# A change to a kernel

A Trainium2 kernel in raw Bass. Each change is traced through the code before it is run; then its result is given, and at the end why.

## The inputs

From the reference program:

~~~python
kernel_name = 'mk_seq_preln_d1_jaxref_r4_7b5705'
_drawn_inputs = setup_inputs
def setup_inputs(seed: int=0):
    np.random.seed(seed)
    _w = jnp.asarray
    def _L0_attn_setup():
        import jax, jax.numpy as jnp
        import numpy as np
        D_MODEL = 512
        N_HEADS = 32
        N_KV_HEADS = 8
        D_K = D_MODEL // N_HEADS
        REPS = N_HEADS // N_KV_HEADS
        B, S = (2, 512)
        key = jax.random.key(seed)
        ks = jax.random.split(key, 6)
        sd = 1.0 / np.sqrt(D_MODEL)
        return {'x': jax.random.normal(ks[0], (B, S, D_MODEL), jnp.float32), 'Wq': jax.random.normal(ks[1], (D_MODEL, N_HEADS * D_K), jnp.float32) * sd, 'bq': jnp.zeros((N_HEADS * D_K,), jnp.float32), 'Wk': jax.random.normal(ks[2], (D_MODEL, N_KV_HEADS * D_K), jnp.float32) * sd, 'bk': jnp.zeros((N_KV_HEADS * D_K,), jnp.float32), 'Wv': jax.random.normal(ks[3], (D_MODEL, N_KV_HEADS * D_K), jnp.float32) * sd, 'bv': jnp.zeros((N_KV_HEADS * D_K,), jnp.float32), 'Wo': jax.random.normal(ks[4], (N_HEADS * D_K, D_MODEL), jnp.float32) * sd, 'bo': jnp.zeros((D_MODEL,), jnp.float32)}
    _L0_attn_in = _L0_attn_setup()
    def _L0_ffn_setup():
        import jax, jax.numpy as jnp
        import numpy as np
        NUM_EXPERTS_PER_TOK = 2
        key = jax.random.key(seed)
        k1, k2, k3, k4 = jax.random.split(key, 4)
        B, S, D, O, E = (4, 512, 512, 512, 8)
        x = jax.random.normal(k1, (B, S, D), dtype=jnp.float32)
        gate_w = jax.random.normal(k2, (E, D), dtype=jnp.float32) * (1.0 / np.sqrt(D))
        expert_w = jax.random.normal(k3, (E, O, D), dtype=jnp.float32) * (1.0 / np.sqrt(D))
        expert_b = jax.random.normal(k4, (E, O), dtype=jnp.float32) * 0.01
        return {'x': x, 'gate_w': gate_w, 'expert_w': expert_w, 'expert_b': expert_b}
    _L0_ffn_in = _L0_ffn_setup()
    _d = {'L0_attn_x': _L0_attn_in['x'], 'L0_attn_Wq': _L0_attn_in['Wq'], 'L0_attn_bq': _L0_attn_in['bq'], 'L0_attn_Wk': _L0_attn_in['Wk'], 'L0_attn_bk': _L0_attn_in['bk'], 'L0_attn_Wv': _L0_attn_in['Wv'], 'L0_attn_bv': _L0_attn_in['bv'], 'L0_attn_Wo': _L0_attn_in['Wo'], 'L0_attn_bo': _L0_attn_in['bo'], 'L0_ffn_gate_w': _L0_ffn_in['gate_w'], 'L0_ffn_expert_w': _L0_ffn_in['expert_w'], 'L0_ffn_expert_b': _L0_ffn_in['expert_b']}
    _x0 = _d['L0_attn_x']
    _d['L0_attn_x'] = jax.random.normal(jax.random.fold_in(jax.random.key(seed), 1), (1, 2048, 512), dtype=_x0.dtype)
    del _x0
    return _d
def setup_inputs(seed=0):
    import zlib
    import numpy as np
    out = dict(_drawn_inputs(seed))
    spreads = {'L0_attn_bq': (0.0, 0.312),
     'L0_attn_bk': (0.0, 0.8),
     'L0_attn_bv': (0.0, 0.1),
     'L0_attn_bo': (0.0, 0.1)}
    factors = {'L0_ffn_expert_b': 8.0}
    for name, (base, spread) in spreads.items():
        noise = np.random.default_rng([zlib.crc32(name.encode()), seed]).standard_normal(out[name].shape)
        drawn = base * np.exp(spread * noise) if base else spread * noise
        out[name] = jnp.asarray(drawn.astype(out[name].dtype))
    for name, factor in factors.items():
        out[name] = (out[name] * factor).astype(out[name].dtype)
    return out
~~~

## The kernel

This version passes the check below. Parts that the changes do not touch are left out, as marked.

~~~python
from contextlib import ExitStack
import concourse.bass as bass
from concourse import mybir
ALU = mybir.AluOpType
ACT = mybir.ActivationFunctionType
AX = mybir.AxisListType
F32 = mybir.dt.float32
BF16 = mybir.dt.bfloat16
U32 = mybir.dt.uint32
F32R = mybir.dt.float32r
P = 128
EPS = 1e-5
def preln_attention_moe(nc, x, Wq, bq, Wk, bk, Wv, bv, Wo, bo, gate_w, expert_w, expert_b, out):
    _, T, D = x.shape
    E = gate_w.shape[1]
    KVD = Wk.shape[1]
    DK = 16
    G = KVD // DK
    REP = D // KVD
    KD = D // P
    CH = 512
    NC = T // CH
    TT = CH // P
    NKT = T // P
    NKC = T // CH
    N = G * NC
# ... lines 27 to 30 left out
    CROW = NTERM * DK
    SROW = CROW + 3
    SLOTS = 8
    LEAD = 2
    PRING = 16
# ... lines 36 to 42 left out
    NS = 2 * T // P + E - 1
    SR = 4
    slots_x = nc.dram_tensor("slots_x", [NS * P, D], F32).ap()
    slots_y = nc.dram_tensor("slots_y", [NS * P, D], F32).ap()
    q_parts = nc.dram_tensor("q_parts", [3, D, T], BF16).ap()
    k_parts = nc.dram_tensor("k_parts", [3, KVD, T], BF16).ap()
    heads_out = nc.dram_tensor("heads_out", [NC, P, TT, G + 1, REP * DK], F32).ap()
    x_t = x.rearrange("a (n p) d -> p (a n) d", p=P)
    out_t = out.rearrange("a (n p) d -> p (a n) d", p=P)
    with ExitStack() as ctx:
        def sb(name, shape, dt=F32):
            return ctx.enter_context(nc.sbuf_tensor(name, shape, dt))
        def sem(name):
            return ctx.enter_context(nc.semaphore(name))
# ... lines 57 to 64 stand in the diff
        bk_sb = sb("bk_sb", [P, 1])
        bo_sb = sb("bo_sb", [P, D])
        ones = sb("ones", [P, P])
        before = sb("before", [P, P])
# ... lines 69 to 72 left out
        slot_no = sb("slot_no", [1, NS, E])
# ... lines 74 to 77 left out
        mv2 = sb("mv2", [P, NKT, 2])
        std2 = sb("std2", [P, NKT])
        rstd2 = sb("rstd2", [P, NKT])
        eps_sb = sb("eps_sb", [P, 1])
# ... lines 82 to 95 left out
        def in_turn(*turns):
            made = []
            for turn in turns:
                with ExitStack() as stack:
                    made.append([stack.enter_context(nc.sbuf_tensor(name, shape, dt)) for name, shape, dt in turn])
            return made
        with nc.sbuf_tensor("we_raw", [P, E, KD, D], F32) as we_raw:
            pass
        we_lo = sb("we_lo", [P, E, KD, D], F32R)
        ((wo_raw, wo_hi), (wo_lo,), (xn2, logits, logits2, pick, first, second, chosen, top, g_exp, totals, counts,
# ... lines 106 to 108 left out
            [("xn2", [P, SR, D], F32),
# ... lines 110 to 123 left out
             ("expert_cmp", [1, NS, E], F32),
             ("expert_f", [1, NS], F32)])
        xs = sb("xs", [P, SR, D])
        ys = sb("ys", [P, SR, D])
        (arena_q, arena_k, arena_p, v_all), = in_turn(
            [("arena_q", [P, 8192], F32),
             ("arena_k", [P, 8192], F32),
# ... lines 131 to 139 stand in the diff
        qf = arena_k[:, 1792:4352].rearrange("p (u s) -> p u s", u=5)
        parts = arena_k[:, 4352:8192].bitcast(BF16).rearrange("p (u a s) -> p u a s", u=5, a=3)
        xn = arena_p[:, 0:2048].rearrange("p (n d) -> p n d", d=D)
        xT = arena_p[:, 2048:4096].rearrange("p (k s) -> p k s", k=KD)
        wq_sb = arena_p[:, 4096:6144].rearrange("p (k n) -> p k n", k=KD)
        wk_sb = arena_p[:, 6144:6656].rearrange("p (k n) -> p k n", k=KD)
        wv_sb = arena_p[:, 6656:7168].rearrange("p (k n) -> p k n", k=KD)
        bv_sb = arena_p[:, 7168:7680].rearrange("p (t n) -> p t n", t=TT)
        q_st = arena_q[:, :].bitcast(BF16).rearrange("p (c h s) -> p c h s", c=SLOTS, h=REP)
# ... lines 149 to 151 left out
        probs = arena_p[:, :].rearrange("p (r s) -> p r s", r=PRING)
        x_dma = [sem(f"x_dma{c}") for c in range(NC)]
# ... lines 154 to 179 left out
        pv_done = sem("pv_done")
# ... lines 181 to 193 left out
        onorm_ready = sem("onorm_ready")
        o_dma = sem("o_dma")
        at_dma = sem("at_dma")
        xr_dma = sem("xr_dma")
        xb_ready = sem("xb_ready")
        wo_split = sem("wo_split")
        we_split = sem("we_split")
        wlo_ready = sem("wlo_ready")
        elo_ready = sem("elo_ready")
        at_full = sem("at_full")
        at_hi = sem("at_hi")
        at_evac = sem("at_evac")
        wo_full = sem("wo_full")
        x2_ready = sem("x2_ready")
# ... lines 208 to 213 stand in the diff
        xt_evac = sem("xt_evac")
        gl_full = sem("gl_full")
        step_g = sem("step_g")
        gd_ready = sem("gd_ready")
# ... lines 218 to 230 left out
        bias_done = sem("bias_done")
        xs_dma = [sem(f"xs_dma{b}") for b in range(SR)]
        y_full = sem("y_full")
        y_evac = sem("y_evac")
# ... lines 235 to 237 left out
        sum2 = sem("sum2")
        out_dma = sem("out_dma")
        sp_passed = sem("sp_passed")
        dve_passed = sem("dve_passed")
        def ring_bank(entry):
            return SBANKS[RING.index(entry) % len(SBANKS)]
        B_OUT, B_MAX = ring_bank(("outputs", 0)), ring_bank(("maxima", 0))
        block = ctx.enter_context(nc.Block())
        @block.gpsimd
        def _(pool):
            pool.memset(ident[:, :], 0.0).then_inc(pool_step, 1)
# ... lines 249 to 269 left out
            pool.dma_start(wg_sb[:, :, :], gate_w.rearrange("(k p) n -> p k n", p=P)).then_inc(wc_dma, 16)
# ... lines 271 to 274 left out
            pool.wait_ge(zero_dma, 16 * NS)
# ... lines 276 to 282 left out
            pool.wait_ge(parts_stored, 1 + 16 * 5 * NC)
# ... lines 284 to 286 left out
            pool.wait_ge(v_evac, 1 + NC)
            with pool.Fori(0, G) as g:
                pool.wait_ge(pv_done, PRING // REP + NKT * NC * g)
                pool.tensor_copy(v_cur[:, :, 0:DK], v_all[:, :, bass.ds(g * DK, DK)]).then_inc(v_ready, 1)
            pool.wait_ge(wc_dma, 16 * (4 + E))
            pool.wait_ge(s_full, UNITS * N)
            for c in range(NC):
                pool.dma_start(x2_all[:, c * TT:(c + 1) * TT, :], x_t[:, c * TT:(c + 1) * TT, :]).then_inc(xr_dma, 16)
                pool.wait_ge(xr_dma, 16 * (c + 1))
                for t in range(TT):
                    tile = x2_all[:, c * TT + t, :]
# ... lines 298 to 310 stand in the diff
                    pool.indirect_dma_start(buf[:, n % SR, :], None, slots_y,
                                            bass.IndirectOffsetOnAxis(ap=slot_i[:, a, n:n + 1],
                                                                      axis=0)).then_inc(yt_dma[n % SR], 16)
        @block.sync
        def _(sp):
            for c in range(NC):
                if c == 1:
                    sp.wait_ge(x_dma[0], 16)
                    sp.sem_inc(x_ready, 1)
                sp.dma_start(x_all[:, c * TT:(c + 1) * TT, :], x_t[:, c * TT:(c + 1) * TT, :]).then_inc(x_dma[c], 16)
            for c in range(1, NC):
                sp.wait_ge(x_dma[c], 16)
                sp.sem_inc(x_ready, 1)
            def wait_first(s, value):
                sp.wait_ge(s, value)
                sp.sem_inc(sp_passed, 1)
            def store_parts(c, u):
                wait_first(parts_ready, 5 * c + u + 1)
                dst = k_parts if u == 0 else q_parts[:, (u - 1) * P:u * P, :]
# ... lines 330 to 334 left out
            def load_keys(groups, done):
                for t in range(NTERM):
                    src = k_parts[K_PART[t]].rearrange("(g d) s -> d g s", d=DK)
                    sp.dma_start(k_st[t * DK:(t + 1) * DK, groups, :], src[:, groups, :]).then_inc(done, 16)
            def load_queries(j):
                g, qc, slot = j // NC, j % NC, j % SLOTS
                for t in range(NTERM):
                    src = q_parts[Q_PART[t]].rearrange("(f d) s -> d f s", d=DK)
                    sp.dma_start(q_st[t * DK:(t + 1) * DK, bass.ds(slot, 1), :, :].squeeze(1),
                                 src[:, bass.ds(g * REP, REP), bass.ds(qc * CH, CH)]).then_inc(q_dma, 16)
                wait_first(q_dma, 16 * NTERM * (j + 1))
            def place_shift(j):
                wait_first(shift_ready, j + 1)
                for a in range(3):
                    dst = q_st[CROW + a:CROW + a + 1, bass.ds(j % SLOTS, 1), :, :].squeeze(1)
# ... lines 350 to 352 left out
            def store_heads(i):
                wait_first(onorm_ready, 1 + i + 1)
                slot = i + NC - 1
                dst = heads_out[bass.ds(slot % NC, 1)].squeeze(0)
                sp.dma_start(dst[:, :, bass.ds(slot // NC, 1), :].squeeze(2),
                             o_norm[:, :, :, :].rearrange("p t h d -> p t (h d)")).then_inc(o_dma, 16)
            store_parts(NC - 1, 0)
            sp.wait_ge(parts_stored, 1 + 16 * (5 * (NC - 1) + 1))
# ... lines 361 to 365 left out
            sp.wait_ge(parts_stored, 1 + 16 * 5 * NC)
# ... lines 367 to 375 left out
            with sp.Fori(N - SLOTS, N - 2) as i:
                store_heads(i)
                place_shift(i + 1)
            def load_heads(c):
                src = heads_out[bass.ds(c, 1)].squeeze(0)
                sp.dma_start(at[:, bass.ds((c + 1) % 2, 1), :, :].squeeze(1),
                             src[:, :, 1:G + 1, :].rearrange("p t g f -> p t (g f)")).then_inc(at_dma, 16)
            sp.wait_ge(o_dma, 1 + 16 * (N - 2))
            sp.wait_ge(v_ready, G)
# ... lines 385 to 395 stand in the diff
                load_heads(c)
            def load_slots(s, b):
                sp.dma_start(xs[:, b, :], slots_x[bass.ds(s * P, P), :]).then_inc(xs_dma[b], 16)
            def store_slots(s, b):
                wait_first(y_evac, SR + s + 1)
                sp.dma_start(slots_y[bass.ds(s * P, P), :], ys[:, b, :]).then_inc(ys_dma[b], 16)
            for b in range(SR):
                sp.wait_ge(sc_dma[b], 32 * (NKT // SR))
            for b in range(SR):
# ... lines 405 to 416 stand in the diff
                wait_first(sum2, SR + n + 1)
                sp.dma_start(out_t[:, bass.ds(n, 1), :], x2_all[:, bass.ds(n, 1), :]).then_inc(out_dma, 16)
            sp.wait_ge(out_dma, 16 * NKT)
        @block.scalar
        def _(act):
            for s, n in ((t_evac, 2), (proj_evac, 5), (p_ready, 3)):
                act.sem_inc(s, n)
# ... lines 424 to 431 left out
            def evacuate_transposes(n, dst, t):
                act.wait_ge(t_full, n + 1)
                act.activation(dst[:, :, t * P:(t + 1) * P],
                               bank[:, 6 + t % 2, :].rearrange("p (k s) -> p k s", k=KD),
                               ACT.Copy).then_inc(t_evac, 1)
            def deviation(c):
                act.wait_ge(mv_ready, c + 1)
                act.activation(std[:, :], mv[:, :, 1], ACT.Sqrt, bias=eps_sb[:, 0:1]).then_inc(std_ready, 1)
            def project_chunk(c, last):
# ... lines 441 to 443 left out
                if not last:
                    deviation(c + 1)
                act.wait_ge(parts_stored, 1 + 16 * 5 * c)
                for u in range(5):
                    act.wait_ge(proj_full, 5 * c + u + 1)
                    bias = bk_sb[:, 0:1] if u == 0 else bq_sb[:, u - 1:u]
                    act.activation(qf[:, u, :], bank[:, u, :], ACT.Identity, bias=bias).then_inc(proj_evac, 1)
                    act.wait_ge(proj_evac, 5 + 5 * c + u + 1)
                    act.activation(parts[:, u, 0, :], qf[:, u, :], ACT.Copy).then_inc(hi_ready, 1)
            deviation(0)
            with act.Fori(0, NC - 1) as c:
                project_chunk(c, False)
# ... lines 456 to 462 stand in the diff
                act.activation(o_acc[:, :], bank[:, 6, :], ACT.Copy).then_inc(o_ready, 1)
            with act.Fori(0, N) as i:
                for u in range(UNITS):
# ... lines 466 to 468 left out
                    if u % REP == 0:
                        act.wait_ge(pv_done, NKT * i + u // REP + 1)
                    act.activation(probs[:, u % PRING, :], bank[:, ring_bank(("score", u)), :],
                                   ACT.Exp, scale=SCALE).then_inc(p_ready, 1)
# ... lines 473 to 496 stand in the diff
            def output_evac(s, b):
# ... lines 498 to 517 stand in the diff
            for s in range(NS // SR * SR, NS):
                slot_step(s, s % SR)
        @block.tensor
        def _(pe):
            pe.wait_ge(ident_ready, 1)
            pe.wait_ge(consts, 4)
            def transpose_tile(n, src, ready, t):
                pe.wait_ge(ready, n[0])
                pe.wait_ge(t_evac, n[1])
                for k in range(KD):
                    mm = pe.transpose(bank[:, 6 + t % 2, k * P:(k + 1) * P], src[:, t, k * P:(k + 1) * P], ident[:, :])
                mm.then_inc(t_full, 1)
            with pe.Fori(0, NC) as c:
# ... lines 531 to 534 left out
                for u in range(5):
                    pe.wait_ge(proj_evac, 5 * c + u + 1)
                    for k in range(KD):
                        w = wk_sb[:, k, :] if u == 0 else wq_sb[:, k, (u - 1) * P:u * P]
                        mm = pe.matmul(bank[:, u, :], w, xT[:, k, :], start=(k == 0), stop=(k == KD - 1))
                    mm.then_inc(proj_full, 1)
                pe.wait_ge(v_evac, c + 1)
                for t in range(TT):
                    for k in range(KD):
                        mm = pe.matmul(bank[:, 5, t * KVD:(t + 1) * KVD], xT[:, k, t * P:(t + 1) * P],
                                       wv_sb[:, k, :], start=(k == 0), stop=(k == KD - 1))
                mm.then_inc(v_full, 1)
            def max_unit(j, m):
                h, qt, half = m // (2 * TT), m // 2 % TT, m % 2
                pe.wait_ge(m_done, MUNITS * j + m + 1)
                qo = (j % SLOTS) * (REP * CH) + h * CH + qt * P
                for q in range(2):
                    mm = pe.matmul(bank[:, 2 + 2 * (m % 2) + q, :], q_flat[0:CROW, bass.ds(qo, P)],
                                   k_flat[0:CROW, bass.ds((j // NC) * T + (2 * half + q) * CH, CH)],
                                   start=True, stop=True)
                mm.then_inc(m_full, 1)
            def max_transpose(j):
                pe.wait_ge(maxq_ready, j + 1)
                pe.transpose(bank[0:REP * TT, B_MAX, 0:P], max_q[:, :], ident[:, :]).then_inc(mT_full, 1)
            def ring_bank_free(i, entry):
# ... lines 560 to 565 left out
                elif kind == "outputs":
                    pe.wait_ge(onorm_ready, 2 + i)
                else:
                    pe.wait_ge(neg_ready, min(i, N - 2) + 3 if isinstance(i, int) else i + 3)
            def score_unit(i, u):
# ... lines 571 to 573 left out
                pe.matmul(bank[:, ring_bank(("score", u)), :], k_flat[0:SROW, bass.ds((i // NC) * T + kt * P, P)],
                          q_flat[0:SROW, bass.ds(qo, CH)], start=True, stop=True).then_inc(s_full, 1)
            def value_product(i, kt):
                pe.wait_ge(p_ready, len(SBANKS) + UNITS * i + REP * (kt + 1))
                for h in range(REP):
                    mm = pe.matmul(bank[32 * h:32 * h + 32, 6, :], v_cur[:, kt, :],
                                   probs[:, (REP * kt + h) % PRING, :],
                                   start=(kt == 0), stop=(kt == NKT - 1))
                mm.then_inc(pv_done, 1)
            def output_transpose(i):
                pe.wait_ge(o_ready, i + 1)
                if isinstance(i, int) and i == N:
                    pe.wait_ge(p_ready, len(SBANKS) + UNITS * N)
                else:
                    ring_bank_free(i, ("outputs", 0))
                for t in range(TT):
                    mm = pe.transpose(bank[:, B_OUT, t * P:(t + 1) * P], o_acc[:, t * P:(t + 1) * P], ident[:, :])
                mm.then_inc(oT_full, 1)
            pe.wait_ge(proj_evac, 5 + 5 * NC)
            pe.wait_ge(v_evac, 1 + NC)
# ... lines 594 to 603 left out
            def attention_step(i, kt, with_max, with_shift):
# ... lines 605 to 609 left out
                if kt >= 1:
                    if kt == 1:
                        pe.wait_ge(v_ready, i // NC + 1)
# ... lines 613 to 636 left out
            other_steps(N - LEAD - 1, True, True)
            for i in range(N - LEAD, N):
                first_step(i, False)
                other_steps(i, False, i < N - 1)
            value_product(N - 1, NKT - 1)
            output_transpose(N)
            def product(out_, lhs, rhs, first=True, last=True):
                terms = [(lhs[0], rhs[0]), (lhs[1], rhs[0]), (lhs[0], rhs[1])]
                for q, (a, w) in enumerate(terms):
                    for k in range(KD):
                        mm = pe.matmul(out_, a(k), w(k), start=(q == 0 and k == 0), stop=(q == 2 and k == KD - 1))
                return mm
# ... lines 649 to 676 stand in the diff
                    mm = pe.transpose(bank[:, 5 + b, k * P:(k + 1) * P], src[:, k * P:(k + 1) * P], ident[:, :])
# ... lines 678 to 695 stand in the diff
            pe.wait_ge(tot_ready, 1)
            pe.matmul(bank[:, 4, 0:P + E], before[:, :], chosen[:, :, :].rearrange("p n e -> p (n e)"),
                      start=True, stop=False)
            pe.matmul(bank[:, 4, 0:P + E], totals[:, :], before_tile[:, :, :].rearrange("p n e -> p (n e)"),
                      start=False, stop=True).then_inc(rank_full, 1)
            with pe.Fori(0, NKT // 2) as m:
                for b in range(2):
                    n = 2 * m + b
                    pe.wait_ge(gw_ready, n + 1)
                    pe.transpose(bank[:, 7, b * P:(b + 1) * P], g_pad[:, b, :], ident[:, :]).then_inc(gT_full, 1)
                    pe.wait_ge(gT_evac, n + 1)
                    pe.wait_ge(bias_done, n + 1)
# ... lines 708 to 719 stand in the diff
                         lambda k: we_lo[:, bass.ds(expert, 1), k, :].squeeze(1)]).then_inc(y_full, 1)
            pe.wait_ge(elo_ready, E)
            pe.wait_ge(expert_ready, 1)
            pe.wait_ge(bias_done, 2 + NKT)
            transpose_slots(0, 0)
            with pe.Fori(0, NS // SR) as m:
                for b in range(SR):
                    slot_step(m * SR + b, b)
            for s in range(NS // SR * SR, NS):
                slot_step(s, s % SR)
        @block.vector
# ... lines 731 to 737 stand in the diff
            dve.memset(v_cur[:, :, DK:2 * DK], 1.0).then_inc(consts, 1)
            dve.memset(g_pad[:, :, :], 0.0).then_inc(consts, 1)
            dve.memset(be_sb[:, :], 0.0).then_inc(consts, 1)
            dve.wait_ge(ident_ready, 1)
            dve.reduce_sum(gates[:, 0, :], ident[:, :].rearrange("p (n e) -> p e n", e=E), AX.X).then_inc(consts, 1)
            dve.wait_ge(consts, 5)
            dve.tensor_copy(before_tile[:, :, :], gates[:, 0:1, :].to_broadcast([P, NKT + 1, E])).then_inc(eye_ready, 1)
            def chain(s, base):
                n = [0]
                def link(ins):
# ... lines 748 to 750 left out
                    dve.sem_inc(dve_passed, 1)
                return link
            STEPS_N, STEPS_S = TT * 2 + 1, 5 * 2
            def normalise_chunk(c):
# ... lines 755 to 760 left out
                dve.sem_inc(mv_ready, 1)
# ... lines 762 to 765 left out
                for t in range(TT):
                    dve.tensor_scalar(xn[:, t, :], x_all[:, bass.ds(c * TT + t, 1), :].squeeze(1), mv[:, t, 0:1],
                                      rstd[:, t:t + 1], ALU.subtract, ALU.mult).then_inc(xn_ready, 1)
            def split_chunk(c):
                link = chain(step_s, STEPS_S * c)
                for u in range(5):
                    dve.wait_ge(hi_ready, 5 * c + u + 1)
                    link(dve.tensor_tensor(qf[:, u, :], qf[:, u, :], parts[:, u, 0, :], ALU.subtract))
                    link(dve.tensor_copy(parts[:, u, 1, :], qf[:, u, :]))
                    dve.tensor_tensor(parts[:, u, 2, :], qf[:, u, :], parts[:, u, 1, :],
                                      ALU.subtract).then_inc(parts_ready, 1)
                dve.wait_ge(v_full, c + 1)
                dve.tensor_tensor(v_all[:, bass.ds(c * TT, TT), :], bank[:, 5, :].rearrange("p (t n) -> p t n", t=TT),
                                  bv_sb[:, :, :], ALU.add).then_inc(v_evac, 1)
            normalise_chunk(0)
            with dve.Fori(0, NC - 1) as c:
# ... lines 782 to 790 stand in the diff
                               AX.X).then_inc(m_done, 1)
            def combine_max(j):
                dve.wait_ge(m_done, 2 + MUNITS * (j + 1))
                dve.reduce_max(max_q[:, :], max_kc[:, :].rearrange("p (r c) -> p r c", c=2),
                               AX.X).then_inc(maxq_ready, 1)
            def make_shift(j, part):
                base = 3 * j
                if part == 0:
                    dve.wait_ge(mT_full, j + 1)
                    dve.wait_ge(shift_dma, 1 + 48 * j)
                    dve.tensor_scalar(negmax[:, :], bank[0:REP * TT, B_MAX, 0:P], -1.0, None,
                                      ALU.mult).then_inc(neg_ready, 1)
# ... lines 803 to 805 left out
                elif part == 2:
                    dve.wait_ge(step_m, base + 1)
                    dve.tensor_tensor(negmax[:, :], negmax[:, :], shift[:, 0, :], ALU.subtract).then_inc(step_m, 1)
# ... lines 809 to 811 left out
                else:
                    dve.wait_ge(step_m, base + 3)
                    dve.tensor_tensor(shift[:, 2, :], negmax[:, :], shift[:, 1, :],
                                      ALU.subtract).then_inc(shift_ready, 1)
            def normalise(i):
                dve.wait_ge(oT_full, i + 1)
                dve.wait_ge(o_dma, 1 + 16 * i)
                o = bank[:, B_OUT, :].rearrange("p (t h f) -> p t h f", t=TT, h=REP)
                dve.reciprocal(o_rec[:, :, :, :], o[:, :, :, DK:DK + 1]).then_inc(rec_ready, 1)
                dve.wait_ge(rec_ready, i + 1)
                dve.tensor_tensor(o_norm[:, :, :, :], o[:, :, :, 0:DK], o_rec[:, :, :, :].to_broadcast([P, TT, REP, DK]),
                                  ALU.mult).then_inc(onorm_ready, 1)
# ... lines 824 to 843 left out
                    dve.wait_ge(maxq_ready, i + LEAD + 1)
            with dve.Fori(0, N - LEAD) as i:
                round_(i, True, True)
# ... lines 847 to 862 stand in the diff
                    dve.sem_inc(dve_passed, 1)
# ... lines 864 to 875 stand in the diff
                    dve.wait_ge(x2_ready, 2 + TT * c + t + 1)
                    dve.sem_inc(dve_passed, 1)
                    dve.bn_stats(stats[:, t, :], tile).then_inc(step_c, 1)
                passed(2 * TT - 1)
                dve.bn_aggr(mv[:, TT - 1, :], stats[:, TT - 1, :]).then_inc(step_c, 1)
                passed(2 * TT)
                dve.tensor_copy(mv2[:, bass.ds(c * TT, TT), :], mv[:, :, :]).then_inc(step_c, 1)
# ... lines 883 to 894 stand in the diff
                                  ALU.subtract, ALU.mult).then_inc(xn2_ready, 1)
            def transposed_lo(q, b):
# ... lines 897 to 911 stand in the diff
            link(dve.memset(chosen[:, NKT:NKT + 1, :], 0.0))
            link(dve.tensor_copy(logits[:, :, :], bank[:, 7, 0:NKT * E].rearrange("p (n e) -> p n e", e=E)))
            def choose(src, a, mask):
                link(dve.reduce_max(top[:, 2 * a, :, :].squeeze(2), src[:, :, :], AX.X))
                link(dve.tensor_tensor(pick[:, :, :], src[:, :, :], top[:, 2 * a, :, :].to_broadcast(tok), ALU.is_equal))
                link(dve.tensor_tensor(pick[:, :, :], pick[:, :, :], rev[:, :, :], ALU.mult))
                link(dve.reduce_max(top[:, 2 * a + 1, :, :].squeeze(2), pick[:, :, :], AX.X))
# ... lines 919 to 921 left out
            link(dve.scalar_tensor_tensor(logits2[:, :, :], first[:, :, :], -3e38, logits[:, :, :], ALU.mult, ALU.add))
            choose(logits2, 1, second)
            dve.tensor_tensor(chosen[:, 0:NKT, :], first[:, :, :], second[:, :, :], ALU.add).then_inc(chosen_ready, 1)
            dve.tensor_tensor(g_exp[:, 0, :, :], top[:, 2, :, :], top[:, 0, :, :], ALU.subtract).then_inc(gd_ready, 1)
            dve.wait_ge(tot_full, 1)
            dve.tensor_copy(totals[:, :], bank[:, 4, 256:256 + P]).then_inc(tot_ready, 1)
# ... lines 928 to 952 left out
            link(dve.tensor_tensor(first[:, :, :], first[:, :, :], g_w[:, 0, :, :].to_broadcast(tok), ALU.mult))
            link(dve.tensor_tensor(second[:, :, :], second[:, :, :], g_w[:, 1, :, :].to_broadcast(tok), ALU.mult))
            link(dve.tensor_tensor(gates[:, :, :], first[:, :, :], second[:, :, :], ALU.add))
            def gate_columns(n, b):
                dve.tensor_copy(g_pad[:, b, 0:E], gates[:, bass.ds(n, 1), :].squeeze(1)).then_inc(gw_ready, 1)
            def add_bias(n, b):
                tile = x2_all[:, bass.ds(n, 1), :].squeeze(1)
                dve.wait_ge(bias_full, n + 1)
# ... lines 961 to 966 stand in the diff
                        dve.wait_ge(sc_dma[(n + 2) % SR], 32 * ((n + 2) // SR))
                        dve.sem_inc(dve_passed, 1)
                    normalise_tile(n + 2, (n + 2) % SR)
                add_bias(n, n % 2)
# ... lines 971 to 982 stand in the diff
                dve.scalar_tensor_tensor(x2_all[:, n, :], xs[:, n % SR, :], g_w[:, 0, n, :], x2_all[:, n, :],
                                         ALU.mult, ALU.add).then_inc(sum1, 1)
                dve.wait_ge(sum1, n + 1)
                dve.scalar_tensor_tensor(x2_all[:, n, :], ys[:, n % SR, :], g_w[:, 1, n, :], x2_all[:, n, :],
                                         ALU.mult, ALU.add).then_inc(sum2, 1)
# ... lines 988 to 1010 left out
~~~

## The check

Each version is built for the chip and then run in the instruction-level simulator with its race detector on. The run must end, and the outputs must be finite and agree with the reference within bounds. A version can fail by a data race, a semaphore race, a deadlock, NaN or inf, wrong values, a read of memory that it has not written, or a refusal by the build. The simulator fills memory that was never written with NaN and refuses most reads of bytes that still belong to an earlier tile.

## Change 1, to the kernel above

~~~diff
--- before.py
+++ after.py
@@ -57,8 +57,6 @@
         bank = ctx.enter_context(nc.psum_tensor("bank", [P, 8, CH], F32))
         v_cur = sb("v_cur", [P, NKT, 2 * DK])
         wg_sb = sb("wg_sb", [P, KD, E])
-        wg_hi = sb("wg_hi", [P, KD, E], F32R)
-        wg_lo = sb("wg_lo", [P, KD, E], F32R)
         be_sb = sb("be_sb", [P, D])
         ident = sb("ident", [P, P])
         bq_sb = sb("bq_sb", [P, KD])
@@ -131,9 +129,13 @@
              ("arena_p", [P, 8192], F32),
              ("v_all", [P, NKT, KVD], F32)])
         x2_all = sb("x2_all", [P, NKT, D])
-        EA = 6
-        (_, atT_hi, atT_lo, at), (we_hi, x2T_hi, x2T_lo) = in_turn(
-            [("we_hi_early", [P, EA, KD, D], F32R), ("atT_hi", [P, 2, KD, P], F32R), ("atT_lo", [P, 2, KD, P], F32R),
+        EA = 4
+        (_, xg, xgT, lgT, _, atT_hi, atT_lo, at), (we_hi, x2T_hi, x2T_lo) = in_turn(
+            [("we_hi_early", [P, EA, KD, D], F32R),
+             ("xg", [P, 2, D], F32), ("xgT", [P, 2, KD, P], F32),
+             ("lgT", [E, CH], F32),
+             ("spare", [P, 3 * D], F32),
+             ("atT_hi", [P, 2, KD, P], F32R), ("atT_lo", [P, 2, KD, P], F32R),
              ("at", [P, 2, TT, D], F32)],
             [("we_hi", [P, E, KD, D], F32R), ("x2T_hi", [P, 2, KD, P], F32R), ("x2T_lo", [P, 2, KD, P], F32R)])
         x_all = arena_q[:, 0:8192].rearrange("p (n d) -> p n d", d=D)
@@ -208,6 +210,11 @@
         step_c = sem("step_c")
         mv2_ready = sem("mv2_ready")
         std2_ready = sem("std2_ready")
+        xg_ready = sem("xg_ready")
+        gt_full = sem("gt_full")
+        gt_evac = sem("gt_evac")
+        lg_full = sem("lg_full")
+        lgT_ready = sem("lgT_ready")
         xn2_ready = sem("xn2_ready")
         xt_full = sem("xt_full")
         xt_hi = sem("xt_hi")
@@ -298,13 +305,13 @@
                     pool.tensor_tensor(tile, tile, bo_sb[:, :], ALU.add).then_inc(xb_ready, 1)
             pool.wait_ge(slots_ready, 1)
             for n in range(NKT):
-                pool.wait_ge(xn2_ready, NKT + n + 1)
+                pool.wait_ge(xn2_ready, n + 1)
                 for a in range(2):
                     pool.indirect_dma_start(slots_x, bass.IndirectOffsetOnAxis(ap=slot_i[:, a, n:n + 1], axis=0),
                                             xn2[:, n % SR, :], None).then_inc(sc_dma[n % SR], 16)
             for b in range(SR):
                 pool.wait_ge(ys_dma[b], 16 * (len(range(b, NS, SR)) + 1))
-            pool.wait_ge(xt_evac, 2 + NKT + NS)
+            pool.wait_ge(xt_evac, 2 + NS)
             for n in range(NKT):
                 pool.wait_ge(sum2, n + 1)
                 for a, buf in enumerate((xs, ys)):
@@ -385,11 +392,13 @@
             load_heads(0)
             store_heads(N - 2)
             place_shift(N - 1)
-            for i in (N - 1, N):
-                store_heads(i)
+            store_heads(N - 1)
+            sp.wait_ge(o_dma, 1 + 16 * N)
+            sp.wait_ge(at_dma, 16)
+            sp.wait_ge(pv_done, PRING // REP + NKT * N)
+            load_heads(1)
+            store_heads(N)
             sp.wait_ge(o_dma, 1 + 16 * (N + 1))
-            sp.wait_ge(at_dma, 16)
-            load_heads(1)
             with sp.Fori(2, NC) as c:
                 wait_first(at_full, TT * (c - 1))
                 wait_first(at_dma, 16 * c)
@@ -405,12 +414,12 @@
                 load_slots(b, b)
             with sp.Fori(0, (NS - SR) // SR) as m:
                 for b in range(SR):
-                    wait_first(xt_full, NKT + m * SR + b + 1)
+                    wait_first(xt_full, m * SR + b + 1)
                     load_slots((m + 1) * SR + b, b)
                     store_slots(m * SR + b, b)
             for s in range((NS - SR) // SR * SR, NS):
                 if s + SR < NS:
-                    sp.wait_ge(xt_full, NKT + s + 1)
+                    sp.wait_ge(xt_full, s + 1)
                     load_slots(s + SR, s % SR)
                 store_slots(s, s % SR)
             with sp.Fori(0, NKT) as n:
@@ -456,7 +465,6 @@
             project_chunk(NC - 1, True)
             act.wait_ge(wc_dma, 16 * (4 + E))
             act.activation(wo_hi[:, :, :], wo_raw[:, :, :], ACT.Copy).then_inc(wo_split, 1)
-            act.activation(wg_hi[:, :, :], wg_sb[:, :, :], ACT.Copy).then_inc(wo_split, 1)
             act.activation(exp_warm[:, :], eps_sb[:, :], ACT.Exp)
             def copy_outputs(i):
                 act.wait_ge(pv_done, PRING // REP + NKT * i)
@@ -473,24 +481,43 @@
             copy_outputs(N)
             def hi(dst, src):
                 return act.activation(dst, src, ACT.Copy)
-            def expert_hi(e, dst):
-                hi(dst, we_raw[:, bass.ds(e, 1), :, :].squeeze(1)).then_inc(we_split, 1)
-            def attention_hi(c):
-                for t in range(TT):
-                    act.wait_ge(at_full, TT * c + t + 1)
-                    hi(atT_hi[:, t % 2, :, :],
-                       bank[:, 2 + t % 2, :].rearrange("p (k s) -> p k s", k=KD)).then_inc(at_hi, 1)
+            def expert_hi(e):
+                hi(we_hi[:, bass.ds(e, 1), :, :].squeeze(1), we_raw[:, bass.ds(e, 1), :, :].squeeze(1)).then_inc(we_split, 1)
+            def attention_hi(n, t):
+                act.wait_ge(at_full, n + 1)
+                hi(atT_hi[:, t % 2, :, :], bank[:, 2 + t % 2, :].rearrange("p (k s) -> p k s", k=KD)).then_inc(at_hi, 1)
+            def gate_evac(g, t):
+                act.wait_ge(gt_full, g + 1)
+                act.activation(xgT[:, t % 2, :, :], bank[:, t % 2, :].rearrange("p (k s) -> p k s", k=KD),
+                               ACT.Copy).then_inc(gt_evac, 1)
+            def logits_evac(k):
+                act.wait_ge(lg_full, k + 1)
+                act.activation(lgT[:, :], bank[0:E, 6, :], ACT.Copy).then_inc(lgT_ready, 1)
+            def chunk(c, with_gate, last):
+                for t in range(TT):
+                    if not (last and t == TT - 1):
+                        attention_hi(TT * c + t + 1, t + 1)
+                    if with_gate:
+                        gate_evac(TT * (c - 1) + t, t)
+                        if t == 0 and not (isinstance(c, int) and c == 1):
+                            logits_evac(c - 2)
+                expert_hi(c)
+                act.wait_ge(mv2_ready, c + 1)
+                act.activation(std2[:, bass.ds(TT * c, TT)], mv2[:, bass.ds(TT * c, TT), 1],
+                               ACT.Sqrt, bias=eps_sb[:, 0:1]).then_inc(std2_ready, 1)
             act.wait_ge(pv_done, PRING // REP + NKT * N)
-            with act.Fori(0, NC - 1) as c:
-                attention_hi(c)
-                for q in range(2):
-                    expert_hi(2 * c + q, we_hi[:, bass.ds(2 * c + q, 1), :, :].squeeze(1))
-            attention_hi(NC - 1)
-            act.wait_ge(mv2_ready, NC)
-            act.activation(std2[:, :], mv2[:, :, 1], ACT.Sqrt, bias=eps_sb[:, 0:1]).then_inc(std2_ready, 1)
-            act.wait_ge(wo_full, NKT)
-            for e in range(EA, E):
-                hi(we_hi[:, e, :, :], we_raw[:, e, :, :]).then_inc(we_split, 1)
+            attention_hi(0, 0)
+            chunk(0, False, False)
+            chunk(1, True, False)
+            with act.Fori(2, NC - 1) as c:
+                chunk(c, True, False)
+            chunk(NC - 1, True, True)
+            for t in range(TT):
+                gate_evac(TT * (NC - 1) + t, t)
+                if t == 0:
+                    logits_evac(NC - 2)
+            logits_evac(NC - 1)
+            act.wait_ge(gl_full, 1)
             def transposed_hi(q, b):
                 act.wait_ge(xt_full, q + 1)
                 hi(x2T_hi[:, b, :, :], bank[:, 5 + b, :].rearrange("p (k s) -> p k s", k=KD)).then_inc(xt_hi, 1)
@@ -498,20 +525,19 @@
                 act.wait_ge(y_full, s + 1)
                 act.wait_ge(ys_dma[b], 16 * (s // SR + 1) if isinstance(s, int) else 16 * (s // SR) + 16)
                 act.activation(ys[:, b, :], bank[:, b, :], ACT.Copy).then_inc(y_evac, 1)
-            with act.Fori(0, NKT // 2) as m:
-                for b in range(2):
-                    transposed_hi(2 * m + b, b)
             act.wait_ge(gd_ready, 1)
             act.activation(g_exp[:, 1, :, :], g_exp[:, 0, :, :], ACT.Exp).then_inc(ge_ready, 1)
+            for e in range(EA, E):
+                expert_hi(e)
             with act.Fori(0, NKT // 2) as m:
                 for b in range(2):
                     act.wait_ge(gT_full, 2 * m + b + 1)
                     act.activation(g_padT[:, b, :], bank[:, 7, b * P:(b + 1) * P], ACT.Copy).then_inc(gT_evac, 1)
             def slot_step(s, b):
                 if not (isinstance(s, int) and s == NS - 1):
-                    transposed_hi(NKT + s + 1, (b + 1) % 2)
+                    transposed_hi(s + 1, (b + 1) % 2)
                 output_evac(s, b)
-            transposed_hi(NKT, 0)
+            transposed_hi(0, 0)
             with act.Fori(0, NS // SR) as m:
                 for b in range(SR):
                     slot_step(m * SR + b, b)
@@ -649,28 +675,61 @@
             pe.wait_ge(m_done, 2 + MUNITS * N)
             pe.wait_ge(o_ready, N + 1)
             pe.wait_ge(p_ready, len(SBANKS) + UNITS * N)
-            pe.wait_ge(wlo_ready, 2)
+            pe.wait_ge(wlo_ready, 1)
             def transpose_attention(n, t, half):
                 pe.wait_ge(at_evac, n + 1)
                 for k in range(KD):
                     mm = pe.transpose(bank[:, 2 + t % 2, k * P:(k + 1) * P], at[:, half, t, k * P:(k + 1) * P], ident[:, :])
                 mm.then_inc(at_full, 1)
-            def attention_chunk(c, half, last):
-                for t in range(TT):
-                    if t < TT - 1:
-                        transpose_attention(c * TT + t + 1, t + 1, half)
-                    elif not last:
-                        pe.wait_ge(at_dma, 16 * (c + 2))
-                        transpose_attention(c * TT + TT, 0, 1 - half)
-                    pe.wait_ge(at_evac, 2 + TT * c + t + 1)
-                    pe.wait_ge(x2_ready, TT * c + t + 1)
-                    product(bank[:, 4 + t % 2, :],
-                            [lambda k: atT_hi[:, t % 2, k, :], lambda k: atT_lo[:, t % 2, k, :]],
-                            [lambda k: wo_hi[:, k, :], lambda k: wo_lo[:, k, :]]).then_inc(wo_full, 1)
+            def gate_transpose(g):
+                pe.wait_ge(xg_ready, g + 1)
+                pe.wait_ge(gt_evac, g + 1)
+                for k in range(KD):
+                    mm = pe.transpose(bank[:, g % 2, k * P:(k + 1) * P], xg[:, g % 2, k * P:(k + 1) * P], ident[:, :])
+                mm.then_inc(gt_full, 1)
+            def gate_logits(g):
+                k, t = g // TT, g % TT
+                if t == 0 and k > 0:
+                    pe.wait_ge(lgT_ready, k)
+                pe.wait_ge(gt_evac, 2 + g + 1)
+                for d in range(KD):
+                    mm = pe.matmul(bank[0:E, 6, t * P:(t + 1) * P], wg_sb[:, d, :], xgT[:, g % 2, d, :],
+                                   start=(d == 0), stop=(d == KD - 1))
+                if t == TT - 1:
+                    mm.then_inc(lg_full, 1)
+            def logits_back(k):
+                pe.wait_ge(lgT_ready, k + 1)
+                for t in range(TT):
+                    n = k * TT + t
+                    mm = pe.transpose(bank[:, 7, n * E:(n + 1) * E], lgT[:, t * P:(t + 1) * P], ident[0:E, 0:E])
+                return mm
+            def attention_chunk(c, half):
+                for t in range(TT):
+                    n, g = c * TT + t, (c - 1) * TT + t
+                    if c < NC:
+                        if t < TT - 1:
+                            transpose_attention(n + 1, t + 1, half)
+                        elif c < NC - 1:
+                            pe.wait_ge(at_dma, 16 * (c + 2))
+                            transpose_attention(n + 1, 0, 1 - half)
+                        pe.wait_ge(at_evac, 2 + n + 1)
+                        pe.wait_ge(x2_ready, n + 1)
+                        product(bank[:, 4 + t % 2, :],
+                                [lambda k: atT_hi[:, t % 2, k, :], lambda k: atT_lo[:, t % 2, k, :]],
+                                [lambda k: wo_hi[:, k, :], lambda k: wo_lo[:, k, :]]).then_inc(wo_full, 1)
+                    if c >= 1:
+                        gate_transpose(g)
+                        if g >= 1:
+                            gate_logits(g - 1)
+                        if t == 2 and c >= 2:
+                            logits_back(c - 2)
+            pe.wait_ge(onorm_ready, N + 2)
             pe.wait_ge(at_dma, 16)
             transpose_attention(0, 0, 1)
-            for c in range(NC):
-                attention_chunk(c, (c + 1) % 2, c == NC - 1)
+            for c in range(NC + 1):
+                attention_chunk(c, (c + 1) % 2)
+            gate_logits(NKT - 1)
+            logits_back(NC - 1).then_inc(gl_full, 1)
             def transpose_x(q, b, src):
                 pe.wait_ge(xt_evac, q + 1)
                 for k in range(KD):
@@ -678,18 +737,6 @@
                 mm.then_inc(xt_full, 1)
             def halves(b):
                 return [lambda k: x2T_hi[:, b, k, :], lambda k: x2T_lo[:, b, k, :]]
-            pe.wait_ge(onorm_ready, N + 2)
-            pe.wait_ge(x2_ready, 2 + NKT)
-            pe.wait_ge(xn2_ready, 1)
-            transpose_x(0, 0, xn2[:, 0, :])
-            for n in range(NKT):
-                if n < NKT - 1:
-                    pe.wait_ge(xn2_ready, n + 2)
-                    transpose_x(n + 1, (n + 1) % 2, xn2[:, (n + 1) % SR, :])
-                pe.wait_ge(xt_evac, 2 + n + 1)
-                mm = product(bank[:, 7, n * E:(n + 1) * E], halves(n % 2),
-                             [lambda k: wg_hi[:, k, :], lambda k: wg_lo[:, k, :]])
-            mm.then_inc(gl_full, 1)
             pe.wait_ge(chosen_ready, 1)
             pe.matmul(bank[:, 4, 256:256 + P], chosen[:, 0:NKT, :].rearrange("p n e -> p (n e)"), ones[:, :],
                       start=True, stop=True).then_inc(tot_full, 1)
@@ -708,12 +755,12 @@
                     pe.matmul(bank[:, b, :], g_padT[:, b, :], be_sb[:, :], start=True, stop=True).then_inc(bias_full, 1)
             def transpose_slots(s, b):
                 pe.wait_ge(xs_dma[b], 16 * (s // SR + 1) if isinstance(s, int) else 16 * (s // SR) + 16)
-                transpose_x(NKT + s, b % 2, xs[:, b, :])
+                transpose_x(s, b % 2, xs[:, b, :])
             def slot_step(s, b):
                 expert = pe.value_load(expert_i[0:1, bass.ds(s, 1)], min_val=0, max_val=E - 1)
                 if not (isinstance(s, int) and s == NS - 1):
                     transpose_slots(s + 1, (b + 1) % SR)
-                pe.wait_ge(xt_evac, 2 + NKT + s + 1)
+                pe.wait_ge(xt_evac, 2 + s + 1)
                 pe.wait_ge(y_evac, s + 1)
                 product(bank[:, b, :], halves(b % 2),
                         [lambda k: we_hi[:, bass.ds(expert, 1), k, :].squeeze(1),
@@ -731,7 +778,7 @@
         def _(dve):
             for s, n in ((v_evac, 1), (parts_stored, 1), (pv_done, PRING // REP), (m_done, 2), (neg_ready, 1),
                          (shift_dma, 1), (onorm_ready, 1), (o_dma, 1), (x2_ready, 2),
-                         (at_evac, 2), (xt_evac, 2), (bias_done, 2), (y_evac, SR), (sum2, SR),
+                         (at_evac, 2), (gt_evac, 2), (xt_evac, 2), (bias_done, 2), (y_evac, SR), (sum2, SR),
                          *((ys_dma[b], 16) for b in range(SR))):
                 dve.sem_inc(s, n)
             dve.memset(eps_sb[:, :], EPS).then_inc(consts, 1)
@@ -782,9 +829,8 @@
                 normalise_chunk(c + 1)
                 split_chunk(c)
             split_chunk(NC - 1)
-            dve.wait_ge(wo_split, 2)
+            dve.wait_ge(wo_split, 1)
             dve.tensor_tensor(wo_lo[:, :, :], wo_raw[:, :, :], wo_hi[:, :, :], ALU.subtract).then_inc(wlo_ready, 1)
-            dve.tensor_tensor(wg_lo[:, :, :], wg_sb[:, :, :], wg_hi[:, :, :], ALU.subtract).then_inc(wlo_ready, 1)
             def reduce_unit(j, m):
                 dve.wait_ge(m_full, MUNITS * j + m + 1)
                 dve.reduce_max(max_kc[:, m:m + 1], bank[:, 2 + 2 * (m % 2):4 + 2 * (m % 2), :].rearrange("p a s -> p (a s)"),
@@ -847,16 +893,27 @@
             round_(N - 2, False, True)
             round_(N - 1, False, False)
             normalise(N)
-            def expert_lo(e, e_hi):
+            def expert_lo(e):
                 dve.wait_ge(we_split, e + 1)
-                dve.tensor_tensor(we_lo[:, bass.ds(e, 1), :, :].squeeze(1), we_raw[:, bass.ds(e, 1), :, :].squeeze(1), e_hi,
-                                  ALU.subtract).then_inc(elo_ready, 1)
+                dve.tensor_tensor(we_lo[:, bass.ds(e, 1), :, :].squeeze(1), we_raw[:, bass.ds(e, 1), :, :].squeeze(1),
+                                  we_hi[:, bass.ds(e, 1), :, :].squeeze(1), ALU.subtract).then_inc(elo_ready, 1)
             def attention_lo(n, t):
                 dve.wait_ge(at_hi, n + 1)
                 dve.tensor_tensor(atT_lo[:, t % 2, :, :], bank[:, 2 + t % 2, :].rearrange("p (k s) -> p k s", k=KD),
                                   atT_hi[:, t % 2, :, :], ALU.subtract).then_inc(at_evac, 1)
-            STEPS_C = TT * 2 + 1
-            def attention_chunk(c, last):
+            STEPS_C = TT * 2 + 2
+            def gate_tile(g, t):
+                dve.wait_ge(gt_evac, g + 1)
+                dve.sem_inc(dve_passed, 1)
+                dve.tensor_scalar(xg[:, t % 2, :], x2_all[:, bass.ds(g, 1), :].squeeze(1),
+                                  mv2[:, bass.ds(g, 1), 0], rstd2[:, bass.ds(g, 1)],
+                                  ALU.subtract, ALU.mult).then_inc(xg_ready, 1)
+            def deviations(c):
+                dve.wait_ge(std2_ready, c)
+                dve.reciprocal(rstd2[:, bass.ds(TT * (c - 1), TT)], std2[:, bass.ds(TT * (c - 1), TT)]).then_inc(step_c, 1)
+                dve.wait_ge(step_c, STEPS_C * c)
+                dve.sem_inc(dve_passed, 1)
+            def attention_chunk(c, with_gate, last):
                 base = STEPS_C * c
                 def passed(step):
                     dve.wait_ge(step_c, base + step)
@@ -864,12 +921,16 @@
                 for t in range(TT):
                     if not (last and t == TT - 1):
                         attention_lo(c * TT + t + 1, t + 1)
+                    if with_gate:
+                        if t == 0:
+                            deviations(c)
+                        gate_tile(TT * (c - 1) + t, t)
                     tile = x2_all[:, bass.ds(c * TT + t, 1), :].squeeze(1)
                     dve.wait_ge(wo_full, TT * c + t + 1)
                     dve.wait_ge(xb_ready, TT * c + t + 1)
                     dve.tensor_tensor(tile, bank[:, 4 + t % 2, :], tile, ALU.add).then_inc(x2_ready, 1)
                     if t == 0:
-                        expert_lo(c, we_hi[:, bass.ds(c, 1), :, :].squeeze(1))
+                        expert_lo(c)
                     else:
                         passed(2 * t - 1)
                         dve.bn_aggr(mv[:, t - 1, :], stats[:, t - 1, :]).then_inc(step_c, 1)
@@ -883,12 +944,13 @@
                 passed(2 * TT + 1)
                 dve.sem_inc(mv2_ready, 1)
             attention_lo(0, 0)
-            with dve.Fori(0, NC - 1) as c:
-                attention_chunk(c, False)
-            attention_chunk(NC - 1, True)
-            dve.wait_ge(std2_ready, 1)
-            dve.reciprocal(rstd2[:, :], std2[:, :]).then_inc(step_c, 1)
-            dve.wait_ge(step_c, STEPS_C * NC + 1)
+            attention_chunk(0, False, False)
+            with dve.Fori(1, NC - 1) as c:
+                attention_chunk(c, True, False)
+            attention_chunk(NC - 1, True, True)
+            deviations(NC)
+            for t in range(TT):
+                gate_tile(TT * (NC - 1) + t, t)
             def normalise_tile(n, b):
                 dve.tensor_scalar(xn2[:, b, :], x2_all[:, bass.ds(n, 1), :].squeeze(1),
                                   mv2[:, bass.ds(n, 1), 0], rstd2[:, bass.ds(n, 1)],
@@ -897,15 +959,6 @@
                 dve.wait_ge(xt_hi, q + 1)
                 dve.tensor_tensor(x2T_lo[:, b, :, :], bank[:, 5 + b, :].rearrange("p (k s) -> p k s", k=KD),
                                   x2T_hi[:, b, :, :], ALU.subtract).then_inc(xt_evac, 1)
-            for n in range(2):
-                normalise_tile(n, n)
-            with dve.Fori(0, NKT // SR) as m:
-                for b in range(SR):
-                    transposed_lo(SR * m + b, b % 2)
-                    if b < 2:
-                        normalise_tile(SR * m + b + 2, b + 2)
-                    else:
-                        normalise_tile((SR * m + b + 2) % NKT, b - 2)
             link = chain(step_g, 0)
             tok = [P, NKT, E]
             dve.wait_ge(gl_full, 1)
@@ -961,6 +1014,8 @@
                 dve.tensor_tensor(tile, bank[:, b, :], tile, ALU.add).then_inc(bias_done, 1)
             gate_columns(0, 0)
             gate_columns(1, 1)
+            for n in range(2):
+                normalise_tile(n, n)
             for n in range(NKT):
                 if n + 2 < NKT:
                     if n + 2 >= SR:
@@ -971,12 +1026,11 @@
                 if n + 2 < NKT:
                     gate_columns(n + 2, n % 2)
                 if n % 4 == 3:
-                    e = E // 2 + n // 4
-                    expert_lo(e, we_hi[:, e, :, :])
+                    expert_lo(EA + n // 4)
             with dve.Fori(0, (NS - 1) // 2) as m:
                 for b in range(2):
-                    transposed_lo(NKT + 2 * m + b, b)
-            transposed_lo(NKT + NS - 1, 0)
+                    transposed_lo(2 * m + b, b)
+            transposed_lo(NS - 1, 0)
             for n in range(NKT):
                 dve.wait_ge(yt_dma[n % SR], 32 * (n // SR + 1))
                 dve.wait_ge(bias_done, 2 + n + 1)
~~~

### Trace

1. Hunks in order, with T=2048, D=512, KD=4, TT=4, NC=4, NKT=16, N=32, E=8.
 - `wg_hi`, `wg_lo` are removed.
 - `EA` goes 6 to 4; `xg`, `xgT`, `lgT`, `spare` are added to the first turn.
 - New semaphores `xg_ready`, `gt_full`, `gt_evac`, `lg_full`, `lgT_ready`.
 - Pool: `xn2_ready` and `xt_evac` counts lose NKT.
 - Sync: `load_heads(1)` moves before `store_heads(N)`; `xt_full` counts lose NKT.
 - Scalar: no `wg_hi` copy; `chunk(c, ...)` replaces the attention loop, with gate evacuations (banks 0/1, 6) and one `expert_hi` per chunk, after the t loop; experts 4..7 move after the gate Exp.
 - Tensor: gate transposes (banks 0/1), logits (bank 6), logits back (bank 7) are woven into the attention chunks; the old `xn2` gate loop goes.
 - Vector: `gt_evac` is seeded with 2; `wo_split` waits 1; `gate_tile`, `deviations` added; `STEPS_C` is 10; the first `xn2` tiles are made later.

2. Layout. `x2_all` takes 32 KiB, the size and place of `arena_q`. `we_hi_early` is then 4·4·512·4 = 32 KiB, over `arena_k`. `xg` 4 KiB, `xgT` 4, `lgT` 2 and `spare` 6 fill 64–80 KiB. `atT_hi` is at 80–84, `atT_lo` at 84–88, `at` at 88–104. Before, 48 + 32 = 80 also put `atT_hi` at 80, so these addresses are unchanged. `at[:, 1]` lies on `v_all`, `at[:, 0]` on probs slots 12–15.

3. Does the earlier `load_heads(1)` read complete heads? `store_heads(i)` writes slot i+3: i=30 gives slot 33, chunk 1, group entry 8, the last for chunk 1. `sp.wait_ge(o_dma, 1 + 16 * N)` is 513, which is 32 stores, i=0..31. Chunk 1 is in DRAM. The write to `at[:, 0]` needs the probs reads finished: `sp.wait_ge(pv_done, PRING // REP + NKT * N)` is 4 + 512, every value product. `store_heads(N)` does not gate any of these, so no cycle arises on this queue: `normalise(N)` waits `o_dma` 513, which store 31 supplies.

4. `wo_split` and `wlo_ready`. One increment each now, waited as 1 on both the vector and tensor sides. The counts match.

5. The start of attention on the three engines. `at_evac` is seeded with 2 (`(at_evac, 2)`) and otherwise raised only by `attention_lo`. Tensor's `transpose_attention(n)` waits `at_evac` n+1, so it needs n−1 finished `attention_lo` calls. The product of tile n waits `2 + n + 1`, so it needs n+1 of them.

6. Tensor, chunk 0 by hand.
 - transpose 0: `at_evac` 1, free; `at_dma` 16.
 - t=0: transpose 1 (`at_evac` 2, free); product 0 waits 3, one lo.
 - t=1: transpose 2 (3, one lo); product 1 waits 4, two lo's.
 - t=2: transpose 3 (4, two lo's); product 2 waits 5, three lo's.
 - t=3: transpose 4 (`at_dma` 32, `at_evac` 5), raising `at_full` to 5.

7. Scalar, chunk 0. First `attention_hi(0, 0)`, then `chunk(0, False, False)`: t=0 gives `attention_hi(1, 1)`, waiting `at_full` 2; t=1 gives 2, waiting 3; t=2 gives 3, waiting 4; t=3 gives `attention_hi(TT * c + t + 1, t + 1)` = tile 4, waiting `at_full` 5. `last` is False, so tile 4 is not skipped. Only after that loop comes `expert_hi(c)`, at the indentation of the `for`, which raises `we_split` to 1.

8. Vector, chunk 0. `attention_lo(0, 0)` raises `at_evac` to 3. `attention_chunk(0, False, False)`, t=0: `attention_lo(1, 1)` raises it to 4. Then it waits `wo_full` 1 (product 0, which can run), adds into `x2_all`, and reaches `if t == 0: expert_lo(c)`, whose first line is `dve.wait_ge(we_split, e + 1)` = 1. `attention_lo(2, 2)` comes only at t=1, after this.

9. Question: can `we_split` reach 1 without `attention_lo(2)`? Scalar needs `at_full` 5 first. That is raised by transpose 4 on Tensor, which needs `at_evac` 5; product 2, earlier in Tensor's program, needs the same 5. The value stands at 4. The fifth count is `attention_lo(2)`, behind Vector's wait on `we_split`. The cycle is closed:
 - Vector waits `we_split` ≥ 1, from Scalar.
 - Scalar waits `at_full` ≥ 5, from Tensor.
 - Tensor waits `at_evac` ≥ 5, from Vector.

10. Is there another source? `we_split` is raised only inside `expert_hi`; the other calls, `for e in range(EA, E)`, come later on Scalar. `at_evac` has no other increment in the printed lines. The Trainium skill describes separate in-order instruction streams that meet only through semaphores, so no later Vector instruction can step ahead of the blocked one.

11. Does the same reading also hang the version before? There, Scalar's `attention_hi(c)` in chunk 0 covered tiles 0..3, the last waiting `at_full` 4. Transpose 3 needs `at_evac` 4, which `attention_lo(0)` and `attention_lo(1)` give before Vector reaches `expert_lo(0)`. So `expert_hi(0)` ran and the wait was met. The shift by one tile, hi for tile 4 ahead of `expert_hi(0)`, makes the difference.

12. Remaining places, briefly. The gate stage's operands look legal: `lgT` is [8, 512] with `ident[0:E, 0:E]`, the logits fill `bank[0:E, 6, ...]` in 128 columns, and Pool touches no PSUM. `STEPS_C` = 10 counts nine steps plus the reciprocal; for c=1 `step_c` 10 is 9 from chunk 0 plus that one. `xg` is first written in chunk 1, which is never reached. The slot counts lose NKT consistently on Pool, Sync, Scalar, Tensor and Vector.

13. Weighing. Nothing traced ahead of the attention output stage races or is refused, and the only moved access there, `load_heads(1)`, is closed by the `pv_done` and `o_dma` waits. The cycle of step 9 depends on fixed program order, not timing, so it should be met on every schedule in chunk 0. The forecast is a run that stops with Vector, Scalar and Tensor waiting on one another.

Verdict before the run: it deadlocks (chance of passing: 3 in 100).

### Result

The version deadlocked.

~~~text
DeadlockException: Deadlock detected!
simulate(): machine quiescent with 18 timeline(s) still parked — deadlock:
  core 0 I-1484: parked on SemWait { wait: SyncWait { sync_type: semaphore, id: 153, ant_name: Some("at_full"), wait_mode: sem_ge_imm, wait_value: Some(5), wait_reg: None }, receive_overhead_ns: 8 }
  core 0 I-175: parked on SemWait { wait: SyncWait { sync_type: semaphore, id: 178, ant_name: Some("slots_ready"), wait_mode: sem_ge_imm, wait_value: Some(1), wait_reg: None }, receive_overhead_ns: 8 }
  core 0 I-3642: parked on SemWait { wait: SyncWait { sync_type: semaphore, id: 155, ant_name: Some("at_evac"), wait_mode: sem_ge_imm, wait_value: Some(5), wait_reg: None }, receive_overhead_ns: 12 }
[cut]
~~~

## Trying a fix

Step 9 found it: I-1484 is Scalar's `at_full` 5, I-3642 Tensor's `at_evac` 5; Vector's `we_split` wait is not in the cut message. I-175 is Pool behind `slots_ready`. `expert_hi(c)` after the loop set it off; it must precede the last `attention_hi`, and t=0 matches `expert_lo(c)`.

~~~diff
--- before.py
+++ after.py
@@ -502,5 +502,6 @@
                         if t == 0 and not (isinstance(c, int) and c == 1):
                             logits_evac(c - 2)
-                expert_hi(c)
+                    if t == 0:
+                        expert_hi(c)
                 act.wait_ge(mv2_ready, c + 1)
                 act.activation(std2[:, bass.ds(TT * c, TT)], mv2[:, bass.ds(TT * c, TT), 1],
~~~

With `expert_hi(c)` at t=0, `we_split` reaches c+1 without needing `attention_lo` of tile 4c+2, so Vector proceeds. The gate evacuation and logits evacuation ahead of it need only `gate_tile` and Tensor work that precede `expert_lo(c)`. Each expert is still copied once, with no change in counts or space. The risk is the gate stage, never reached so far: its reused banks, `lgT`, and the left-out lines could hide a race. Chance of passing: 82 in 100.

The patched version passed the check.

The run confirms the whole kernel as patched in the simulator, including the gate stage and the earlier `load_heads(1)`; the patched version was not run on a chip. The patch cures the wait cycle. `expert_hi(c)` now stands ahead of three `attention_hi` calls in chunks 0 to 2 and of two in chunk 3. "it must precede the last `attention_hi`" is enough for chunk 0 alone: in chunks 1 to 3 it must also precede the `gate_evac` at t=1. Both hold only while `expert_lo(c)` stays at `t == 0`; moving that behind the t loop on Vector is another place to mend.

## Why change 1 failed

The rule comes from the code: in-order programs on three engines close a cycle when each waits for a count that another raises only after its own wait. Before the change, Scalar reached `expert_hi` without needing the next chunk's first tile, so no cycle formed. A chip would hang too; the Trainium skill's page on debugging hangs names an unsatisfiable set of dependencies and semaphore waits as a cause.

The trace in hindsight. The forecast was right. Step 9 decided it, on the counts of steps 6 to 8.

Step 10 is false in "the other calls, `for e in range(EA, E)`": `expert_hi` is also called from `chunk(1, ...)`, the `Fori(2, NC - 1)` loop and `chunk(NC - 1, ...)`. All come after chunk 0 on Scalar, so the cycle stands.

Step 12 did not follow the gate waits against `expert_hi` in chunks 1 to 3. A second cycle lay there, which the failing version never reached: `gate_evac` at t=1 needs Vector's `gate_tile` at t=1, which stands behind `expert_lo(c)`. At `t == 0` on Scalar, `expert_hi(c)` comes ahead of that `gate_evac`, so the same edit breaks both. The patched version settles that the gate stage and the earlier `load_heads(1)` pass the check.

To carry over. When an instruction that raises a count is moved, or other waits come to stand ahead of it, as when a software-pipelined loop is shifted by one tile, follow each of those waits to its source. None may depend, through any engine, on a step that stands behind a wait for that same count.
